# A change to a kernel

A Trainium2 kernel in raw Bass. Each change is traced through the code before it is run; then its result is given, and at the end why.

## The inputs

From the reference program:

~~~python
kernel_name = 'mk_seq_preln_d2_jaxref_r8_9fd5c4'
~~~

The reference program's inputs, by name, type and shape:

~~~text
L0_attn_hidden_states: float32 [1, 1024, 256]
L0_attn_w_qkv: float32 [256, 8192]
L0_attn_w_z: float32 [256, 4096]
L0_attn_w_b: float32 [256, 32]
L0_attn_w_a: float32 [256, 32]
L0_attn_conv_w: float32 [8192, 4]
L0_attn_dt_bias: float32 [32]
L0_attn_A_log: float32 [32]
L0_attn_norm_gamma: float32 [128]
L0_attn_w_out: float32 [4096, 256]
L0_ffn_W1: float32 [512, 256]
L0_ffn_b1: float32 [512]
L0_ffn_W2: float32 [512, 512]
L0_ffn_b2: float32 [512]
L0_ffn_W3: float32 [256, 512]
L0_ffn_b3: float32 [256]
L1_attn_Wq: float32 [256, 256]
L1_attn_bq: float32 [256]
L1_attn_Wk: float32 [256, 256]
L1_attn_bk: float32 [256]
L1_attn_Wv: float32 [256, 256]
L1_attn_bv: float32 [256]
L1_attn_Wo: float32 [256, 256]
L1_attn_bo: float32 [256]
L1_ffn_w_norm: float32 [256]
L1_ffn_w_router: float32 [256, 32]
L1_ffn_w_gate: float32 [32, 256, 176]
L1_ffn_w_up: float32 [32, 256, 176]
L1_ffn_w_down: float32 [32, 176, 256]
L1_ffn_sw_gate: float32 [256, 704]
L1_ffn_sw_up: float32 [256, 704]
L1_ffn_sw_down: float32 [704, 256]
L1_ffn_w_shared_gate: float32 [256, 1]
~~~

## The kernel

This version passes the check below. Parts that the changes do not touch are left out, as marked.

~~~python
from contextlib import ExitStack
import concourse.bass as bass
from concourse import mybir
ALU = mybir.AluOpType
ACT = mybir.ActivationFunctionType
AX_X = mybir.AxisListType.X
F32 = mybir.dt.float32
U32 = mybir.dt.uint32
P = 128
T = 1024
D = 256
KD = D // P
# ... lines 13 to 15 left out
class Alloc:
    psum_banks = None
    def __init__(self, nc, stack, stage, outer=None):
        self.nc, self.stack, self.stage, self.outer = nc, stack, stage, outer
        self.next_bank = 0
        self.sems = []
    def sb(self, name, shape, dtype=F32):
        return self.stack.enter_context(self.nc.sbuf_tensor(f"{self.stage}_{name}", shape, dtype))
    def psum(self, shape):
        first = self.next_bank
        self.next_bank += -(-int(shape[1] * (shape[2] if len(shape) > 2 else 1)) // 512)
        ap = self.psum_banks[:, first:self.next_bank].rearrange("p a b -> p (a b)")
        return ap.rearrange("p (a b) -> p a b", b=shape[2]) if len(shape) > 2 else ap
    def sem(self, name, stage=None):
        stage = stage or self.stage
        if self.outer:
            return self.outer.sem(name, stage)
        self.sems.append(self.stack.enter_context(self.nc.semaphore(f"{stage}_{name}")))
        return self.sems[-1]
    def clear_sems(self):
        with self.nc.Block() as block:
            @block.gpsimd
            def _(pool):
                for s in self.sems:
                    pool.sem_clear(s)
def bc_mid(ap, n):
    p, m = ap.shape
    return ap.unsqueeze(1).to_broadcast([p, n, m])
def bc_last(ap, n):
    p, m = ap.shape
    return ap.unsqueeze(2).to_broadcast([p, m, n])
def layernorm_transposed(nc, a, x, hT, ident, eps, prefetch=None, rms_weight=None, weight_ready=None, xn=None):
# ... lines 48 to 61 left out
    with nc.Block() as block:
# ... lines 63 to 67 left out
        def _(dve):
# ... lines 69 to 94 left out
            for u in range(4):
                dve.wait_ge(s_flip, u + 1)
                kd, half = u // 2, u % 2
                out = hT[:, kd, half * 512:(half + 1) * 512]
                src = flip[u][:].rearrange("p a b -> p (a b)")
# ... lines 100 to 111 left out
        def _(pe):
            for u in range(4):
                kd, half = u // 2, u % 2
# ... lines 115 to 119 left out
HK = 16
HD = 2
C = NT
IT = C * HD
# ... lines 124 to 126 left out
G_, NGAM, GAM, TAIL, GAMC, BETA = range(6)
NQ = 6
STEPS = range(HK + 2)
INVERT = range(0, HK)
# ... lines 131 to 133 left out
class Uses:
    def __init__(self, sem, names, steps, before=0):
        self.sem, self.names = sem, names if callable(names) else (lambda h: names)
# ... lines 137 to 141 left out
    def base(self, h):
        return self.start[h]
    def done(self, h, name):
        return self.start[h] + list(self.names(h)).index(name) + 1
    def end(self, h):
        return self.start[h + 1]
    def ahead(self, h, name):
        return self.done(h, name) - 1
QUANTA = [(c, part) for c in range(C) for part in range(3) if (c, part) != (0, 0)]
NQUANTA = len(QUANTA)
PLAN = [
    [("z0", 0)],
    [("p0", None)],
    [("k0", 1), ("p1", None)],
    [("k1", 2), ("z1", 3)],
    [("norm_q", 0)],
    [("v0", 1), ("v1", 2), ("v2", 3)],
    [("p2", None), ("decay0", 1)],
    [("p3", None), ("decay1", 2), ("decay2", 0)],
    [("decay3", 0)],
    [("kk0", 1), ("kk1", 3), ("v3", 0)],
    [("y6a", 3), ("y6b", 0), ("z2", 1)],
    [("p4", None)],
    [("p5", None), ("flip0", 0)],
    [("norm_k", 1), ("u6a", 3), ("u6b", 0)],
    [("attn0", 1), ("flip1", 2), ("y7_0", 0)],
    [("z3", 1)],
# ... lines 169 to 176 left out
BANK = {name: b for row in PLAN for name, b in row}
# ... lines 178 to 193 left out
def gated_delta(nc, x, hT, consts, d):
    with ExitStack() as stack:
        a = Alloc(nc, stack, "gdn")
        with ExitStack() as inner:
            layernorm_transposed(nc, Alloc(nc, inner, "norm1", a), x, hT, consts["ident"], EPS_LN)
        coef = a.sb("coef", [P, NQ, HK, IT])
        conv_w = a.sb("conv_w", [P, HK, 4, 4])
        gamma = a.sb("gamma", [P, 1])
        powers = a.sb("powers", [P, 2 * C])
# ... lines 203 to 211 stand in the diff
        a = Alloc(nc, stack, "gate", outer)
        w_ba = a.sb("w_ba", [P, KD, 64])
        dt_b = a.sb("dt_b", [P, 32])
        a_log = a.sb("a_log", [P, 32])
# ... lines 216 to 222 left out
        sp = a.sb("sp", [P, C, 32])
        g = a.sb("g", [P, C, 32])
        tot = a.sb("tot", [P, HK * IT])
        diff = a.sb("diff", [P, HK * IT])
        acc = a.psum([P, C, 64])
        cum = a.psum([P, 512])
        total = a.psum([P, 512])
# ... lines 230 to 235 stand in the diff
        s_in = [a.sem(f"in{i}") for i in range(5)]
        s_mm, s_v, s_a, s_cum = a.sem("mm"), a.sem("vector_step"), a.sem("scalar_step"), a.sem("cum")
        def by_head(ap):
            return ap.rearrange("p c (h e) -> p h c e", e=HD)
        def q(k):
            return coef[:, k].rearrange("p h i -> p (h i)")
        def q4(k):
            return coef[:, k].rearrange("p h (c e) -> p h c e", e=HD)
        with nc.Block() as block:
            @block.sync
            def _(sp_):
                sp_.dma_start(w_ba[:], d["w_ba"]).then_inc(s_in[0], 16)
                sp_.dma_start(dt_b[:], d["dt_bias"].to_broadcast([P, 32])).then_inc(s_in[1], 16)
                sp_.dma_start(a_log[:], d["A_log"].to_broadcast([P, 32])).then_inc(s_in[2], 16)
                sp_.dma_start(conv_w[:], d["conv_w"]).then_inc(s_in[3], 16)
                sp_.dma_start(gamma[:], d["gamma"]).then_inc(s_in[4], 16)
                sp_.wait_ge(s_bt, 1)
                sp_.dma_start(beta_dram.rearrange("(half p) t -> p half t", p=P), beta_t[:]).then_inc(s_bstore, 16)
                sp_.wait_ge(s_bstore, 16)
                by_block = beta_dram.rearrange("(h e c) (b i) -> e (c b) h i", e=HD, c=C, i=BLK)
                for e in range(HD):
# ... lines 257 to 265 stand in the diff
                pool.memset(powers[:, C:2 * C], -0.5)
                pool.memset(minus_half[:], -0.5)
            @block.tensor
            def _(pe):
                pe.wait_ge(s_in[0], 16)
                for c in range(C):
                    for kd in range(KD):
                        ins = pe.matmul(acc[:, c], hT[:, kd, c * P:(c + 1) * P], w_ba[:, kd],
# ... lines 274 to 276 left out
                rows = beta_by_e[:].rearrange("p h e c -> p (h e c)")
                for half in range(2):
                    ins = pe.transpose(turned[:, half], rows[:, half * P:(half + 1) * P], consts["ident"][:])
                ins.then_inc(s_turned, 1)
# ... lines 281 to 286 stand in the diff
                act.activation(neg_rate[:], a_log[:], ACT.Exp).then_inc(s_a, 1)
                act.wait_ge(s_v, 2)
                act.activation(e_b[:], ba[:, :, 0:32], ACT.Exp, scale=-1.0).then_inc(s_a, 1)
                act.wait_ge(s_v, 4)
                act.activation(l1[:], ay[:], ACT.Exp, scale=-1.0).then_inc(s_a, 1)
                act.wait_ge(s_v, 7)
                act.activation(ay[:], l1[:], ACT.Ln).then_inc(s_a, 1)
                act.wait_ge(s_v, 11)
                act.wait_ge(s_cum, 2)
                act.activation(q(GAM), diff[:], ACT.Exp).then_inc(s_a, 1)
                act.activation(q(GAMC), tot[:], ACT.Exp).then_inc(s_a, 1)
                act.wait_ge(s_v, 13)
                act.activation(q(TAIL), tot[:], ACT.Exp).then_inc(s_a, 1)
            @block.vector
            def _(dve):
                dve.memset(ones[:], 1.0).then_inc(s_v, 1)
                dve.wait_ge(s_mm, 1)
                dve.tensor_copy(ba[:], acc[:]).then_inc(s_v, 1)
                dve.wait_ge(s_in[1], 16)
                dve.wait_ge(s_v, 2)
                dve.tensor_tensor(y[:], ba[:, :, 32:64], bc_mid(dt_b[:], C), ALU.add).then_inc(s_v, 1)
                dve.wait_ge(s_v, 3)
                dve.scalar_tensor_tensor(ay[:], y[:], -1.0, y[:], ALU.mult, ALU.max).then_inc(s_v, 1)
                dve.wait_ge(s_a, 2)
                dve.tensor_scalar(e_b[:], e_b[:], 1.0, None, ALU.add).then_inc(s_v, 1)
                dve.wait_ge(s_v, 5)
                dve.reciprocal(q4(BETA), by_head(e_b[:])).then_inc(s_v, 1)
                dve.wait_ge(s_v, 6)
                dve.tensor_copy(beta_by_e[:], q4(BETA).rearrange("p h c e -> p h e c")).then_inc(s_beta, 1)
                dve.wait_ge(s_a, 3)
                dve.tensor_scalar(l1[:], l1[:], 1.0, None, ALU.add).then_inc(s_v, 1)
                dve.wait_ge(s_a, 4)
                dve.scalar_tensor_tensor(sp[:], y[:], 0.0, ay[:], ALU.max, ALU.add).then_inc(s_v, 1)
                dve.wait_ge(s_v, 8)
                dve.scalar_tensor_tensor(g[:], sp[:], -1.0, bc_mid(neg_rate[:], C), ALU.mult, ALU.mult).then_inc(s_v, 1)
                dve.wait_ge(s_v, 9)
                dve.tensor_copy(q4(G_), by_head(g[:])).then_inc(s_v, 1)
                dve.wait_ge(s_turned, 1)
                dve.tensor_copy(beta_t[:], turned[:, 0:2]).then_inc(s_bt, 1)
# ... lines 326 to 338 stand in the diff
    y = [a.sb(f"y{j}", [P, T]) for j in range(4)]
    kT = [a.sb(f"kT{i}", [P, T]) for i in range(3)]
    qT = [a.sb(f"qT{i}", [P, T]) for i in range(2)]
    k_tok = [a.sb(f"k_tok{i}", [P, C, P]) for i in range(2)]
    v_s = [a.sb(f"v_s{i}", [P, IT, P]) for i in range(2)]
    k_norm, q_norm = a.sb("k_norm", [P, C]), a.sb("q_norm", [P, C])
    k_root = a.sb("k_root", [P, C])
# ... lines 346 to 352 stand in the diff
    XT = a.sb("XT", [P, BLK // 2, BLK])
    tmp = a.sb("tmp", [P, BLK // 2, BLK])
    own_row = a.sb("own_row", [P, BLK // 2, BLK])
    nd = a.sb("nd", [P, BLK])
    rnd = a.sb("rnd", [P, BLK])
    cb = a.sb("cb", [P, BLK])
    Xh = a.sb("Xh", [P, IT, HALF])
    Y6, Y7 = tmp, Xh
    Uf = [a.sb(f"Uf{i}", [P, IT, P]) for i in range(2)]
    At = [a.sb(f"At{i}", [P, IT, P]) for i in range(2)]
    kd = nc.dram_tensor("kk_blocks", (C, NB, BLK, BLK), F32, kind="Internal").ap()
# ... lines 364 to 377 left out
    bank = [a.psum([P, 4, P]) for i in range(4)]
# ... lines 379 to 383 left out
    def per_head(sem, *names, before=0, steps=INVERT):
        return Uses(a.sem(sem), names, steps, before)
    full = [Uses(a.sem(f"bank{b}_full"), lambda h, b=b: bank_plan(h, b), STEPS) for b in range(4)]
    free = [Uses(a.sem(f"bank{b}_free"), lambda h, b=b: bank_plan(h, b), STEPS) for b in range(4)]
# ... lines 388 to 391 left out
    dt_ready = per_head("dt_ready", *[f"dt{c}" for c in range(C - 1)], steps=SCAN)
    og_ready = per_head("og_ready", *[f"og{c}" for c in range(C)], steps=SCAN)
    sq_ready = per_head("squares_summed", *[f"sq{c}{e}" for c in range(C) for e in range(HD)], steps=SCAN)
    pair_full = per_head("pair_full", "0", "1", "2", "3", before=4, steps=AHEAD)
    pair_base = per_head("pair_base_written", "0", "1", "2", "3", before=4, steps=AHEAD)
    conv_done = per_head("conv_tap_done", *[f"{j}{t}" for j in range(4) for t in range(3)], before=12, steps=AHEAD)
    w_in_ready = per_head("w_in_loaded", "w", before=1, steps=AHEAD)
    w_z_ready = per_head("w_z_loaded", "w", steps=SCAN)
    w_o_ready = per_head("w_o_loaded", "w", steps=FINISH)
    k_ready = per_head("keys_ready", "k", "sk", before=2, steps=AHEAD)
# ... lines 402 to 408 stand in the diff
    cb_step = per_head("block_scale_step", "nd", "rnd", "cb")
    solve_step = per_head("solve_step", "scale", "init", *[f"{o}{j}" for j in range(BLK - 1) for o in "ma"])
    xd_stored = per_head("inverse_blocks_stored", "0", "1")
    u_loaded = per_head("inverse_blocks_loaded", "0", "1", "2", "3")
    xh_ready = per_head("inverse_blocks_turned", "0", "1", "2")
    x10_ready = per_head("x10_written", "it")
    uf_ready = per_head("inverse_decayed", "0", "1")
    tail_dve = Uses(a.sem("tail_vector"), ["rqs", "rq2", "var0", "var", "fac", "ogn0", "ogn1", "ogn2", "ogn3"], FINISH)
    tail_pow = per_head("tail_pow", "it", steps=FINISH)
    s_const, s_own = a.sem("constants_ready"), a.sem("own_row_loaded")
    s_first_kk, s_first_kneg, s_first_norm, s_first_sum = (a.sem(n) for n in ("first_kk", "first_kneg", "first_norm", "first_norm_read"))
    def flat(ap):
        return ap.rearrange("p a b -> p (a b)")
    def wait(eng, use, value, times=1):
        if value > 0:
            eng.wait_ge(use.sem, value * times)
    with nc.Block() as block:
        @block.sync
        def _(sp):
            def weights(name, use, h, tile):
                sp.dma_start(tile[:], d[name][h]).then_inc(use.sem, 16)
            def key_blocks(h):
                wait(sp, blk_loaded, blk_loaded.base(h), 16)
                for b in range(NB):
                    r = slice(BLK * b, BLK * (b + 1))
                    sp.dma_start(kd[:, b].rearrange("c i j -> i c j"), kneg[h % 2][r, :, r]).then_inc(kd_stored.sem, 16)
                wait(sp, xd_stored, xd_stored.base(h), 16)
                sp.wait_ge(kd_stored.sem, kd_stored.end(h) * 16)
# ... lines 437 to 442 stand in the diff
            weights("w_in", w_in_ready, 1, w_in)
            sp.wait_ge(s_first_kneg, 2)
# ... lines 445 to 450 stand in the diff
                    wait(sp, a_full, a_full.base(h))
                    sp.wait_ge(solve_step.sem, solve_step.end(h))
                    wait(sp, u_loaded, u_loaded.base(h), 16)
                    for s in range(2):
                        sp.dma_start(xd[:, :, :, s].rearrange("k b n i -> (k b) n i"), XT[64 * s:64 * s + 64]).then_inc(xd_stored.sem, 16)
                    sp.wait_ge(xd_stored.sem, xd_stored.end(h) * 16)
                    for b in range(NB):
                        r = slice(BLK * b, BLK * (b + 1))
                        sp.dma_start(Uf[h % 2][r, :, r], xd[:, b].rearrange("k n s i -> (n s) k i")).then_inc(u_loaded.sem, 16)
                if h in AHEAD:
                    for name in ("kk0", "kk1"):
                        sp.wait_ge(free[BANK[name]].sem, free[BANK[name]].done(h, name))
                    key_blocks(h + 1)
                if h in SCAN and h < HK:
# ... lines 465 to 470 stand in the diff
                    sp.wait_ge(full[BANK["out3"]].sem, full[BANK["out3"]].done(h, "out3"))
                    weights("w_o", w_o_ready, h - 1, w_o)
        @block.tensor
        def _(pe):
            def project(u, out):
                j, half = u // 2, u % 2
                for kd_ in range(KD):
                    ins = pe.matmul(out[:, half * 512:(half + 1) * 512], w_in[:, kd_, j * P:(j + 1) * P],
                                    hT[:, kd_, half * 512:(half + 1) * 512], start=kd_ == 0, stop=kd_ == KD - 1)
# ... lines 480 to 490 left out
            def scan_quantum(h, c, part):
                old, cs = (h - 1) % 2, slice(c * P, (c + 1) * P)
                if part == 0:
                    pe.wait_ge(a_free.sem, a_free.ahead(h, f"ks{c}"))
                    pe.matmul(flat(bank_a[:, 0:2]), kT[(h - 1) % 3][:, cs], flat(S[:]), start=True, stop=True).then_inc(a_full.sem, 1)
                    pe.wait_ge(b_free.sem, b_free.ahead(h, f"qs{c}"))
                    pe.matmul(flat(bank_b[:, 0:2]), qT[old][:, cs], flat(S[:]), start=True, stop=True).then_inc(b_full.sem, 1)
                elif part == 1:
                    if c % 4 == 0:
                        pe.wait_ge(uf_ready.sem, uf_ready.base(h) - 1 + c // 4)
                    wait(pe, a_free, a_free.ahead(h, f"tx{c}"))
# ... lines 502 to 505 left out
                else:
                    pe.wait_ge(a_free.sem, a_free.done(h, f"tx{c}"))
                    wait(pe, b_free, b_free.ahead(h, f"o{c}"))
# ... lines 509 to 511 left out
                    if c < C - 1:
                        pe.wait_ge(dt_ready.sem, dt_ready.done(h, f"dt{c}"))
                        pe.matmul(flat(bank_a[:, 0:2]), k_tok[old][:, c], flat(Dt[:]), start=True, stop=True).then_inc(a_full.sem, 1)
            def product(h, name):
                u = int(name[-1]) if name[-1].isdigit() else 0
                par = h % 2
                if name.startswith("p"):
                    if u == 0:
                        pe.wait_ge(w_in_ready.sem, w_in_ready.done(h, "w") * 16)
                    if u % 2 == 0:
                        pe.wait_ge(conv_done.sem, conv_done.ahead(h, f"{u // 2}0"))
# ... lines 523 to 527 left out
                elif name == "k0":
                    pe.wait_ge(k_ready.sem, k_ready.base(h) - 1)
                elif name == "kk0":
                    pe.wait_ge(k_ready.sem, k_ready.done(h, "k"))
                elif name == "norm_k":
                    pe.wait_ge(k_ready.sem, k_ready.done(h, "sk"))
                elif name == "norm_q":
# ... lines 535 to 542 stand in the diff
                    pe.wait_ge(w_o_ready.sem, w_o_ready.done(h, "w") * 16)
                    for k in range(4):
                        pe.wait_ge(free[BANK[f"flip{k}"]].sem, free[BANK[f"flip{k}"]].done(h, f"flip{k}"))
                elif name == "y6a":
                    pe.wait_ge(xh_ready.sem, xh_ready.end(h))
                    pe.wait_ge(free[BANK["y6b"]].sem, free[BANK["y6b"]].ahead(h, "y6b"))
                elif name == "u6a":
                    pe.wait_ge(free[BANK["u6b"]].sem, free[BANK["u6b"]].ahead(h, "u6b"))
                elif name == "y7_0":
# ... lines 552 to 558 stand in the diff
                        c = 2 * u + j
                        for k in range(KD):
                            ins = pe.matmul(flat(bank[b][:, 2 * j:2 * j + 2]), hT[:, k, c * P:(c + 1) * P], w_z[:, k],
                                            start=k == 0, stop=k == KD - 1)
# ... lines 563 to 570 stand in the diff
                    for j in range(4):
                        ins = pe.transpose(bank[b][:, j], kT[h % 3][:, (4 * u + j) * P:(4 * u + j + 1) * P], ident[:])
                    ins.then_inc(full[b].sem, 1)
                elif name.startswith("v"):
                    for j in range(4):
                        c, e = 2 * u + j // 2, j % 2
                        ins = pe.transpose(bank[b][:, j], y[2 + e][:, c * P:(c + 1) * P], ident[:])
                    ins.then_inc(full[b].sem, 1)
                elif name.startswith("flip"):
                    for i in range(4):
                        ins = pe.transpose(bank[b][:, i], og[par][:, 4 * u + i], ident[:])
                    ins.then_inc(full[b].sem, 1)
                elif name.startswith("out"):
# ... lines 584 to 588 left out
                    ins.then_inc(full[b].sem, 1)
                elif name.startswith("attn"):
# ... lines 591 to 593 left out
                    ins.then_inc(full[b].sem, 1)
                elif name == "y6a":
# ... lines 596 to 600 left out
                    ia.then_inc(full[ba].sem, 1)
                    ib.then_inc(full[bb].sem, 1)
                elif name == "u6a":
# ... lines 604 to 610 left out
                    ib.then_inc(full[bb].sem, 1)
                    ia.then_inc(full[ba].sem, 1)
                elif name.startswith("y7"):
# ... lines 614 to 616 left out
                    ins.then_inc(full[b].sem, 1)
                elif name.startswith("u7"):
# ... lines 619 to 623 left out
                    ins.then_inc(full[b].sem, 1)
# ... lines 625 to 644 left out
        def _(act):
            def conv_base(j, head, out, fulls):
                act.wait_ge(pair_full.sem, fulls)
                act.activation(y[j][:], out, ACT.Copy, scale=conv_w[:, head, j, 3:4]).then_inc(pair_base.sem, 1)
# ... lines 649 to 651 left out
            def key_squares(h, before):
                act.wait_ge(k_ready.sem, before)
# ... lines 654 to 670 left out
            def squares(h, c):
# ... lines 672 to 674 left out
                for e in range(HD):
                    wait(act, sq_ready, sq_ready.ahead(h, f"sq{c}{e}"))
                    act.activation(junk[:], og[(h - 1) % 2][:, c * HD + e], ACT.Square,
                                   accum_out=ms[:, c * HD + e:c * HD + e + 1]).then_inc(sq_ready.sem, 1)
# ... lines 679 to 684 stand in the diff
                        if j == 1:
                            act.wait_ge(full[BANK["norm_q"]].sem, full[BANK["norm_q"]].done(h, "norm_q"))
                        elif j >= 2:
# ... lines 688 to 694 stand in the diff
                    if u == 0:
                        wait(act, og_ready, og_ready.base(h))
# ... lines 697 to 706 stand in the diff
                    act.activation(flat(Y6[32:64]), flat(bank[b][:])[32:64], ACT.Copy).then_inc(free[b].sem, 1)
                elif name == "y6b":
                    act.activation(flat(Y6[96:128]), flat(bank[b][:])[96:128], ACT.Copy).then_inc(free[b].sem, 1)
                elif name == "u6a":
                    mine = flat(bank[b][:]).rearrange("p (i n) -> p i n", n=BLK)
                    act.activation(Xh[32:64, :, 0:32], mine[32:64], ACT.Copy).then_inc(x10_ready.sem, 1)
                    act.activation(Uf[par][0:32, :, 32:64], mine[0:32], ACT.Copy).then_inc(free[b].sem, 1)
                elif name == "u6b":
                    mine = flat(bank[b][:]).rearrange("p (i n) -> p i n", n=BLK)
                    act.activation(Uf[par][64:96, :, 96:128], mine[64:96], ACT.Copy).then_inc(free[b].sem, 1)
                elif name.startswith("y7"):
                    act.activation(flat(Y7[64:128, 8 * u:8 * u + 8]), flat(bank[b][:])[64:128], ACT.Copy).then_inc(free[b].sem, 1)
                elif name.startswith("u7"):
                    mine = flat(bank[b][:]).rearrange("p (e c n) -> p e c n", e=HD, n=HALF)
                    dst = Uf[par][:].rearrange("p (e c) i -> p e c i", e=HD)
                    act.activation(dst[0:64, :, 4 * u:4 * u + 4, 64:128], mine[0:64], ACT.Copy).then_inc(free[b].sem, 1)
            def activations(h, k):
                if h in INVERT:
                    conv = conv_done.base(h)
                    if k == 0:
                        act.wait_ge(conv_done.sem, conv - 6)
                        wait(act, b_full, b_full.base(h))
# ... lines 729 to 735 left out
                if h in AHEAD:
                    if k == AT["keys"]:
                        wait(act, a_full, a_full.base(h))
# ... lines 739 to 745 left out
            for u in range(2):
                act.wait_ge(s_first_kk, u + 1)
                act.activation(flat(kneg[0][:, 4 * u:4 * u + 4]), pair[:, 512 * u:512 * u + 512], ACT.Copy, scale=-1.0).then_inc(s_first_kneg, 1)
# ... lines 749 to 758 left out
        def _(dve):
# ... lines 760 to 767 left out
            def scan_quantum(h, c, part):
# ... lines 769 to 778 left out
                else:
# ... lines 780 to 800 left out
                    else:
                        dve.tensor_tensor(mine, bank_b[:, 0:2], O1[:], ALU.add).then_inc(b_free.sem, 1)
                    dve.wait_ge(b_free.sem, b_free.done(h, f"o{c}"))
                    dve.tensor_tensor(mine, mine, gate, ALU.mult).then_inc(og_ready.sem, 1)
            def block_scales(h):
                dve.wait_ge(blk_loaded.sem, blk_loaded.end(h) * 16)
                wait(dve, solve_step, solve_step.base(h))
                diag = flat(A0[:])[:, 0:BLK * BLK:BLK + 1]
                dve.tensor_scalar(nd[:], diag, -1.0, EPS, ALU.mult, ALU.add).then_inc(cb_step.sem, 1)
# ... lines 810 to 812 left out
                dve.tensor_tensor(cb[:], rnd[:], beta_rows[:, h], ALU.mult).then_inc(cb_step.sem, 1)
            def turn_blocks(h):
                dve.wait_ge(u_loaded.sem, u_loaded.end(h) * 16)
# ... lines 816 to 819 left out
            def decay_inverse(h, u):
                b = BANK[f"u7_{u}"]
                dve.wait_ge(free[b].sem, free[b].done(h, f"u7_{u}"))
                part = Uf[h % 2][:].rearrange("p (e c) i -> p e c i", e=HD)[:, :, 4 * u:4 * u + 4]
                mine = Dm[:].rearrange("p (c e) i -> p e c i", e=HD)[:, :, 4 * u:4 * u + 4]
                dve.tensor_tensor(part, part, mine, ALU.mult).then_inc(uf_ready.sem, 1)
            def norm_factors(h):
                dve.wait_ge(tail_pow.sem, tail_pow.done(h, "it"))
                dve.tensor_tensor(fac[:].rearrange("p (c e) -> p c e", e=HD), rs[:].rearrange("p (c e) -> p c e", e=HD),
                                  bc_last(rqs[:], HD), ALU.mult).then_inc(tail_dve.sem, 1)
            def normalize(h, u):
# ... lines 831 to 833 left out
                dve.tensor_tensor(mine, mine, bc_last(fac[:, 4 * u:4 * u + 4], P), ALU.mult).then_inc(tail_dve.sem, 1)
            def evacuate(h, name):
                par, b = h % 2, BANK[name]
                u = int(name[-1]) if name[-1].isdigit() else 0
                if name in ("k0", "k1"):
                    dve.wait_ge(full[b].sem, full[b].done(h, name))
                    dve.tensor_copy(flat(k_tok[par][:, 4 * u:4 * u + 4]), flat(bank[b][:])).then_inc(free[b].sem, 1)
                elif name == "norm_k":
                    dve.wait_ge(full[b].sem, full[b].done(h, name))
                    dve.wait_ge(k_root_ready.sem, k_root_ready.base(h))
                    dve.tensor_scalar(k_norm[:], bank[b][:, 0, 0:C], EPS, None, ALU.add).then_inc(free[b].sem, 1)
                elif name == "norm_q":
                    dve.wait_ge(full[b].sem, full[b].done(h, name))
                    wait(dve, q_root_ready, q_root_ready.base(h))
                    dve.tensor_scalar(q_norm[:], bank[b][:, 0, 0:C], EPS, None, ALU.add).then_inc(free[b].sem, 1)
                elif name.startswith("v"):
                    if u == 0:
                        dve.wait_ge(k_root_ready.sem, k_root_ready.base(h))
                    dve.wait_ge(full[b].sem, full[b].done(h, name))
                    dve.tensor_tensor(v_s[par][:, 4 * u:4 * u + 4].rearrange("p (c e) i -> p c (e i)", e=HD),
                                      bank[b][:].rearrange("p (c e) i -> p c (e i)", e=HD),
                                      bc_last(k_root[:, 2 * u:2 * u + 2], HD * P), ALU.mult).then_inc(free[b].sem, 1)
                elif name.startswith("out"):
# ... lines 857 to 862 stand in the diff
                    for j in range(4):
                        it = 2 * (4 * u + j)
                        ins = dve.tensor_tensor(At[par][:, it:it + 2], bc_mid(bank[b][:, j], 2), Dm[:, it:it + 2], ALU.mult)
                    ins.then_inc(free[b].sem, 1)
            def variance(h):
                dve.wait_ge(q_root_ready.sem, q_root_ready.done(h - 2, "it"))
                dve.tensor_scalar(rqs[:], q_root[h % 2][:], float(P) ** -0.5, None, ALU.mult).then_inc(tail_dve.sem, 1)
                dve.wait_ge(tail_dve.sem, tail_dve.done(h, "rqs"))
                dve.tensor_tensor(rq2[:], rqs[:], rqs[:], ALU.mult).then_inc(tail_dve.sem, 1)
                dve.wait_ge(tail_dve.sem, tail_dve.done(h, "rq2"))
                dve.wait_ge(sq_ready.sem, sq_ready.end(h - 1))
                dve.tensor_tensor(var[:].rearrange("p (c e) -> p c e", e=HD), ms[:].rearrange("p (c e) -> p c e", e=HD),
                                  bc_last(rq2[:], HD), ALU.mult).then_inc(tail_dve.sem, 1)
                dve.wait_ge(tail_dve.sem, tail_dve.done(h, "var0"))
                dve.tensor_scalar(var[:], var[:], 1.0 / P, EPS, ALU.mult, ALU.add).then_inc(tail_dve.sem, 1)
# ... lines 878 to 881 left out
            for j in range(4):
                for t in range(3):
                    conv_tap(j, t, 0, first_pairs[j], j + 1, 3 * j + t)
                if j == 1:
# ... lines 886 to 891 stand in the diff
                        scan_quantum(h, *QUANTA[k])
                    if h in FINISH:
                        if k == AT["variance"]:
                            variance(h)
# ... lines 896 to 899 left out
                    if k == AT["turn"] and h in INVERT:
# ... lines 901 to 905 left out
                    if h in AHEAD:
                        for j, t in TAPS.get(k, ()):
                            conv_tap(j, t, h + 1, pair, pair_base.done(h, str(j)), conv_done.ahead(h, f"{j}{t}"))
                    if k in INVERSE and h in INVERT:
                        decay_inverse(h, INVERSE.index(k))
            for u in range(4):
                b = BANK[f"out{u}"]
# ... lines 913 to 929 stand in the diff
                pool.wait_ge(cb_step.sem, cb_step.done(h, "cb"))
                pool.tensor_tensor(A0[:], A0[:], bc_mid(cb[:], BLK), ALU.mult).then_inc(solve_step.sem, 1)
                wait(pool, xd_stored, xd_stored.base(h), 16)
                pool.tensor_tensor(XT[:], own_row[:], bc_mid(cb[:], BLK // 2), ALU.mult).then_inc(solve_step.sem, 1)
                for j in range(BLK - 1):
                    n, m = j // 2 + 1, BLK - 1 - j
                    pool.wait_ge(solve_step.sem, solve_step.ahead(h, f"m{j}"))
                    pool.tensor_tensor(tmp[:, 0:n, 0:m], bc_last(XT[:, 0:n, j], m), bc_mid(A0[:, j, j + 1:BLK], n),
# ... lines 938 to 946 stand in the diff
            for h in STEPS:
                if h in INVERT:
                    b = BANK["norm_q"]
                    pool.wait_ge(free[b].sem, free[b].done(h, "norm_q"))
                    pool.tensor_tensor(q_root[h % 2][:], q_norm[:], powers[:, C:2 * C], ALU.pow).then_inc(q_root_ready.sem, 1)
# ... lines 952 to 963 stand in the diff
                    b = BANK["u6a"]
                    pool.wait_ge(full[b].sem, full[b].done(h, "u6a"))
                    eliminate(h + 1)
F1 = 512
NF = F1 // P
def perceptron(nc, x, hT, consts, d, load_experts):
    with ExitStack() as stack:
        a = Alloc(nc, stack, "mlp")
# ... lines 972 to 978 left out
        loaded = {n: a.sem(f"{n}_loaded") for n in names}
        def prefetch(sp):
            for n in names:
                src = d[f"mlp_{n}"]
                sp.dma_start(tiles[n][:], src.to_broadcast([P, D]) if n == "b3" else src).then_inc(loaded[n], 16)
# ... lines 984 to 987 left out
        bank = [a.psum([P, 512]) for i in range(4)]
# ... lines 989 to 991 left out
        with nc.Block() as block:
            @block.tensor
            def _(pe):
                pe.wait_ge(loaded["w1"], 16)
                for n, (l, half, f) in enumerate(units):
# ... lines 997 to 1000 left out
                    if l == 1 and f == 0:
                        pe.wait_ge(s_relu, NF * (half + 1))
                    src, w, nk = (hT, w1, KD) if l == 0 else (h[0], w2, NF)
# ... lines 1004 to 1035 left out
NH = 4
DH = D // NH
def attention(nc, x, hT, consts, d):
    ident = consts["ident"]
    with ExitStack() as stack:
# ... lines 1041 to 1046 left out
        def prefetch(sp):
            for n in names:
                src = d[f"attn_{n}"]
# ... lines 1050 to 1065 left out
        bank = [score[0][:, 0:512], score[1][:, 0:512], flip[0][:].rearrange("p a b -> p (a b)"), mix[:]]
        s_full, s_qk, s_v = a.sem("proj_ready"), a.sem("qk_written"), a.sem("v_written")
# ... lines 1068 to 1103 left out
        rows = [(hh, t) for hh in range(NH) for t in range(NT)]
# ... lines 1105 to 1189 left out
        with nc.Block() as block:
            @block.tensor
            def _(pe):
                for u in range(4):
                    f, half = u // 2, u % 2
# ... lines 1195 to 1208 left out
            def _(act):
                for u in range(4):
                    f, half = u // 2, u % 2
# ... lines 1212 to 1225 left out
TOPK = 4
# ... lines 1227 to 1232 left out
def mixture(nc, x, hT, consts, d, w_gu, gu_loaded, buf, ybuf, s_zeroed, out):
    ident = consts["ident"]
    with ExitStack() as stack:
# ... lines 1236 to 1240 left out
        rows = a.sb("rows", [P, NT * TOPK], U32)
# ... lines 1242 to 1249 left out
        def prefetch(sp):
            for n in names:
                src = d[f"moe_{n}"]
# ... lines 1253 to 1263 left out
def route_and_share(nc, a, x, hT, consts, xn, w_r, iota, loaded, sw_gu, sw_down, rows, wv, buf, s_zeroed):
    N = NT * TOPK
    before_, ones = consts["before"], a.sb("ones", [P, P])
# ... lines 1267 to 1290 left out
    s_lg, s_ones, s_r, s_e = a.sem("logits_ready"), a.sem("ones_ready"), a.sem("routing_step"), a.sem("exp_step")
# ... lines 1292 to 1295 left out
    with nc.Block() as block:
# ... lines 1297 to 1349 left out
        def _(dve):
            def hidden(n):
                half, f = units[n]
# ... lines 1353 to 1424 left out
def experts(nc, a, consts, d, w_gu, gu_loaded, buf, ybuf):
    ident = consts["ident"]
    be = [a.sb(f"be{i}", [P, D]) for i in range(UN)]
# ... lines 1428 to 1590 left out
def combine(nc, a, x, rows, wv, ybuf, out):
# ... lines 1592 to 1595 left out
    with nc.Block() as block:
        @block.gpsimd
        def _(pool):
            for n in range(NT * TOPK):
                if n >= NB:
                    pool.wait_ge(s_sum, n - NB + 1)
                pool.indirect_dma_start(out=yg[n % NB][:], out_offset=None, in_=ybuf,
                                        in_offset=bass.IndirectOffsetOnAxis(ap=rows[:, n:n + 1], axis=0)).then_inc(s_g[n % NB], 16)
        @block.vector
        def _(dve):
            for n in range(NT * TOPK):
# ... lines 1607 to 1610 left out
                dve.scalar_tensor_tensor(x[:, t], yg[n % NB][:], wv[:, n:n + 1], x[:, t], ALU.mult, ALU.add).then_inc(s_sum, 1)
        @block.sync
        def _(sp):
            o = out.rearrange("a (t p) n -> p (a t) n", p=P)
            for t in range(NT):
# ... lines 1616 to 1627 stand in the diff
    zeros = a.sb("zeros", [P, D])
    s_const = [a.sem(f"const_{n}_loaded") for n in CONSTS]
    with nc.Block() as block:
        @block.sync
        def _(sp):
            sp.dma_start(x[:], d["x"].rearrange("(t p) n -> p t n", p=P)).then_inc(s_x, 16)
            for n, s in zip(CONSTS, s_const):
                sp.dma_start(consts[n][:], d[n]).then_inc(s, 16)
# ... lines 1636 to 1645 left out
def program(nc, d, out, stages=4):
    with ExitStack() as stack:
        a = Alloc(nc, stack, "main")
        Alloc.psum_banks = stack.enter_context(nc.psum_tensor("psum_banks", [P, 8, 512], F32))
        x = a.sb("x", [P, NT, D])
        hT = a.sb("hT", [P, KD, T])
        buf = nc.dram_tensor("expert_rows", (E * CAP, D), F32, kind="Internal").ap()
        ybuf = nc.dram_tensor("expert_out", (E * CAP, D), F32, kind="Internal").ap()
        s_zeroed = a.sem("expert_rows_zeroed")
        consts = load_constants(nc, a, d, x, buf, s_zeroed)
        gated_delta(nc, x, hT, consts, d)
        w_gu = a.sb("w_gu", [P, E, KD, 2 * FE])
        gu_loaded = [a.sem(f"w_gu{i}_loaded") for i in range(4)]
# ... lines 1659 to 1674 left out
                sp.wait_ge(s_out, 16)
def shape_constants():
    import numpy as np
    j, i = np.indices((P, P))
# ... lines 1679 to 1685 stand in the diff
    def rows(w):
        w = np.asarray(w)
        return w.reshape(w.shape[0] // P, P, -1).transpose(1, 0, 2)
    out = {"x": np.asarray(inp["L0_attn_hidden_states"]).reshape(T, D)}
    w = rows(inp["L0_attn_w_qkv"])
    q, k, v = w[..., :2048], w[..., 2048:4096], w[..., 4096:]
    q, k = (m.reshape(P, KD, HK, P) for m in (q, k))
    v = v.reshape(P, KD, HK, 2 * P)
    out["w_in"] = np.concatenate([k, q, v], -1).transpose(2, 0, 1, 3)
# ... lines 1695 to 1734 left out
~~~

## The check

Each version is built for the chip and then run in the instruction-level simulator with its race detector on. The run must end, and the outputs must be finite and agree with the reference within bounds. A version can fail by a data race, a semaphore race, a deadlock, NaN or inf, wrong values, a read of memory that it has not written, or a refusal by the build. The simulator fills memory that was never written with NaN and refuses most reads of bytes that still belong to an earlier tile.

## Change 1, to the kernel above

~~~diff
--- before.py
+++ after.py
@@ -203,9 +203,9 @@
         minus_half = a.sb("minus_half", [P, IT])
         beta_rows = a.sb("beta_rows", [P, HK, BLK])
         S = a.sb("S", [P, HD, P])
-        gate_coefficients(nc, a, hT, consts, d, coef, conv_w, gamma, powers, minus_half, beta_rows)
+        cum_rows = gate_coefficients(nc, a, hT, consts, d, coef, conv_w, gamma, powers, minus_half, beta_rows)
         with ExitStack() as inner:
-            heads(nc, Alloc(nc, inner, "heads", a), x, hT, consts, d, coef, conv_w, gamma, powers, minus_half, S, beta_rows)
+            heads(nc, Alloc(nc, inner, "heads", a), x, hT, consts, d, coef, conv_w, gamma, powers, minus_half, S, beta_rows, cum_rows)
         a.clear_sems()
 def gate_coefficients(nc, outer, hT, consts, d, coef, conv_w, gamma, powers, minus_half, beta_rows):
     with ExitStack() as stack:
@@ -230,6 +230,9 @@
         turned = a.psum([P, 4, P])
         beta_by_e = a.sb("beta_by_e", [P, HK, HD, C])
         beta_t = a.sb("beta_t", [P, 2, P])
+        cum_t = a.sb("cum_t", [P, 2, 2, P])
+        cum_dram = nc.dram_tensor("cum_dram", (2, HK * IT, P), F32, kind="Internal").ap()
+        s_cturned, s_ct, s_cstore = a.sem("cum_turned"), a.sem("cum_turned_copied"), a.sem("cum_stored")
         beta_dram = nc.dram_tensor("beta_dram", (HK * HD * C, P), F32, kind="Internal").ap()
         s_beta, s_turned, s_bt = a.sem("beta_regrouped"), a.sem("beta_turned"), a.sem("beta_turned_copied")
         s_bstore, s_bload = a.sem("beta_stored"), a.sem("beta_rows_loaded")
@@ -257,9 +260,13 @@
                     for s in range(2):
                         p0 = 64 * s + 32 * e
                         sp_.dma_start(beta_rows[p0:p0 + 32], by_block[e]).then_inc(s_bload, 16)
+                sp_.wait_ge(s_ct, 2)
+                for sign in range(2):
+                    sp_.dma_start(cum_dram[sign].rearrange("(half p) t -> p half t", p=P), cum_t[:, sign]).then_inc(s_cstore, 16)
                 sp_.wait_ge(s_in[3], 16)
                 sp_.wait_ge(s_in[4], 16)
                 sp_.wait_ge(s_bload, 64)
+                sp_.wait_ge(s_cstore, 32)
             @block.gpsimd
             def _(pool):
                 pool.memset(powers[:, 0:C], 0.5)
@@ -281,6 +288,10 @@
                 pe.wait_ge(s_v, 10)
                 pe.matmul(cum[:, 0:HK * IT], consts["upto"][:], q(G_), start=True, stop=True).then_inc(s_cum, 1)
                 pe.matmul(total[:, 0:HK * IT], ones[:], q(G_), start=True, stop=True).then_inc(s_cum, 1)
+                pe.wait_ge(s_v, 11)
+                for half in range(2):
+                    ins = pe.transpose(turned[:, 2 + half], diff[:, half * P:(half + 1) * P], consts["ident"][:])
+                ins.then_inc(s_cturned, 1)
             @block.scalar
             def _(act):
                 act.wait_ge(s_in[2], 16)
@@ -326,13 +337,17 @@
                 dve.wait_ge(s_cum, 2)
                 dve.tensor_copy(tot[:], total[:, 0:HK * IT])
                 dve.tensor_copy(diff[:], cum[:, 0:HK * IT]).then_inc(s_v, 1)
+                dve.wait_ge(s_cturned, 1)
+                dve.tensor_copy(cum_t[:, 0], turned[:, 2:4]).then_inc(s_ct, 1)
+                dve.tensor_scalar(cum_t[:, 1], turned[:, 2:4], -1.0, None, ALU.mult).then_inc(s_ct, 1)
                 dve.wait_ge(s_a, 6)
                 dve.tensor_scalar(q(NGAM), q(GAM), -1.0, None, ALU.mult).then_inc(s_v, 1)
                 dve.wait_ge(s_v, 11)
                 dve.tensor_tensor(tot[:], tot[:], diff[:], ALU.subtract).then_inc(s_v, 1)
                 dve.wait_ge(s_a, 7)
-def heads(nc, a, x, hT, consts, d, coef, conv_w, gamma, powers, minus_half, S, beta_rows):
-    ident, upto, after = consts["ident"], consts["upto"], consts["after"]
+        return cum_dram
+def heads(nc, a, x, hT, consts, d, coef, conv_w, gamma, powers, minus_half, S, beta_rows, cum_rows):
+    ident, upto = consts["ident"], consts["upto"]
     w_in = a.sb("w_in", [P, KD, 4 * P])
     w_z = a.sb("w_z", [P, KD, HD * P])
     w_o = a.sb("w_o", [P, HD, D])
@@ -346,7 +361,9 @@
     q_root = [a.sb(f"q_root{i}", [P, C]) for i in range(2)]
     ones_col = a.sb("ones_col", [P, 1])
     z = a.sb("z", [P, C, HD * P])
-    gU = [a.sb(f"gU{g}", [P, 4, P]) for g in range(4)]
+    row_from = [a.sb(f"row_from{i}", [P, 4, P]) for i in range(2)]
+    row_to = [a.sb(f"row_to{i}", [P, 4, P]) for i in range(2)]
+    limit = a.sb("limit", [P, P])
     Dm = a.sb("Dm", [P, IT, P])
     kneg = [a.sb(f"kneg{i}", [P, C, P]) for i in range(2)]
     A0 = a.sb("A0", [P, BLK, BLK])
@@ -402,7 +419,8 @@
     act_ready = per_head("silu_ready", "q", "sq", "v0", "v1")
     k_root_ready = per_head("key_root_ready", "it", before=1, steps=AHEAD)
     q_root_ready = per_head("query_root_ready", "it")
-    gu_ready = per_head("g_columns_ready", "0", "1", "2", "3")
+    rows_loaded = per_head("gate_rows_loaded", "to", "from")
+    s_ones, s_limit = a.sem("rows_of_ones"), a.sem("limit_written")
     dm_ready = per_head("decay_masked", "0", "1", "2", "3")
     kd_stored = per_head("kk_blocks_stored", "0", "1", "2", "3")
     blk_loaded = per_head("kk_blocks_loaded", "0", "1", "2", "3")
@@ -437,6 +455,10 @@
                 for g in range(4):
                     sp.dma_start(A0[32 * g:32 * g + 32].rearrange("p i j -> p (i j)"),
                                  kd.rearrange("c b i j -> (c b) (i j)")).then_inc(blk_loaded.sem, 16)
+            def gate_rows(h):
+                for sign, rows in enumerate([row_to, row_from]):
+                    src = cum_rows[sign, IT * h:IT * (h + 1)].rearrange("(g s) t -> g s t", g=4)
+                    sp.dma_start(rows[h % 2][sign:P:32], src).then_inc(rows_loaded.sem, 16)
             sp.dma_start(w_in[:], d["w_in"][0]).then_inc(w_in_ready.sem, 16)
             sp.dma_start(own_row[:], d["own_row"]).then_inc(s_own, 16)
             sp.wait_ge(pair_full.sem, 4)
@@ -445,6 +467,9 @@
             key_blocks(0)
             weights("w_z", w_z_ready, 0, w_z)
             weights("w_o", w_o_ready, 0, w_o)
+            sp.wait_ge(s_ones, 4)
+            gate_rows(0)
+            gate_rows(1)
             sp.wait_ge(s_const, 1)
             for h in STEPS:
                 if h in INVERT:
@@ -465,6 +490,8 @@
                     sp.wait_ge(full[BANK["z3"]].sem, full[BANK["z3"]].done(h, "z3"))
                     weights("w_z", w_z_ready, h, w_z)
                 if h + 2 < HK:
+                    sp.wait_ge(full[BANK["decay3"]].sem, full[BANK["decay3"]].done(h, "decay3"))
+                    gate_rows(h + 2)
                     sp.wait_ge(pair_full.sem, pair_full.done(h, "3"))
                     weights("w_in", w_in_ready, h + 2, w_in)
                 if h in FINISH and h <= HK:
@@ -535,8 +562,11 @@
                     pe.wait_ge(act_ready.sem, act_ready.done(h, "sq"))
                 elif name == "v0":
                     pe.wait_ge(act_ready.sem, act_ready.done(h, "v1"))
-                elif name.startswith("decay"):
-                    pe.wait_ge(gu_ready.sem, gu_ready.done(h, str(u)))
+                elif name == "decay0":
+                    pe.wait_ge(rows_loaded.sem, rows_loaded.end(h) * 16)
+                    for g in range(1, 4):
+                        more = free[BANK[f"decay{g}"]]
+                        wait(pe, more, more.ahead(h, f"decay{g}"))
                 elif name.startswith("flip"):
                     pe.wait_ge(tail_dve.sem, tail_dve.done(h, f"ogn{u}"))
                 elif name == "out0":
@@ -552,7 +582,7 @@
                     pe.wait_ge(x10_ready.sem, x10_ready.done(h, "it"))
                 elif name == "u7_0":
                     pe.wait_ge(free[BANK["u6b"]].sem, free[BANK["u6b"]].done(h, "u6b"))
-                if name not in ("y6b", "u6b"):
+                if name not in ("y6b", "u6b", "decay1", "decay2", "decay3"):
                     wait(pe, free[b], free[b].ahead(h, name))
                 if name.startswith("z"):
                     for j in range(2):
@@ -563,8 +593,13 @@
                     ins.then_inc(full[b].sem, 1)
                 elif name.startswith("kk"):
                     key_products(bank[b], u, kT[(h + 1) % 3]).then_inc(full[b].sem, 1)
-                elif name.startswith("decay"):
-                    pe.matmul(flat(bank[b][:]), after[:], flat(gU[u][:]), start=True, stop=True).then_inc(full[b].sem, 1)
+                elif name == "decay0":
+                    for s in range(4):
+                        for g in range(4):
+                            r, out = slice(32 * g, 32 * g + 2), bank[BANK[f"decay{g}"]]
+                            ins = pe.matmul(out[:, s], row_from[par][r, s], row_to[par][r, s], start=True, stop=True)
+                            if s == 3:
+                                ins.then_inc(full[BANK[f"decay{g}"]].sem, 1)
                 elif name.startswith("norm"):
                     norms(bank[b][:, 0], y[int(name == "norm_q")]).then_inc(full[b].sem, 1)
                 elif name.startswith("k"):
@@ -679,6 +714,11 @@
             def evacuate(h, name):
                 par, b = h % 2, BANK[name]
                 u = int(name[-1]) if name[-1].isdigit() else 0
+                if name.startswith("decay"):
+                    act.wait_ge(free[b].sem, free[b].done(h, name))
+                    part = flat(Dm[:, 4 * u:4 * u + 4])
+                    act.activation(part, part, ACT.Exp).then_inc(dm_ready.sem, 1)
+                    return
                 if name.startswith("p"):
                     if u % 2:
                         j = u // 2
@@ -688,7 +728,7 @@
                             act.wait_ge(full[BANK["v3"]].sem, full[BANK["v3"]].done(h, "v3"))
                         conv_base(j, h + 1, pair[:], pair_full.done(h, str(j)))
                     return
-                if not (name[0] in "zuy" or name[:2] in ("kk", "fl", "de")):
+                if not (name[0] in "zuy" or name[:2] in ("kk", "fl")):
                     return
                 act.wait_ge(full[b].sem, full[b].done(h, name))
                 if name.startswith("z"):
@@ -697,10 +737,6 @@
                     act.activation(z[:, 2 * u:2 * u + 2].rearrange("p a b -> p (a b)"), flat(bank[b][:]), ACT.Silu).then_inc(free[b].sem, 1)
                 elif name.startswith("kk"):
                     act.activation(flat(kneg[1 - par][:, 4 * u:4 * u + 4]), flat(bank[b][:]), ACT.Copy, scale=-1.0).then_inc(free[b].sem, 1)
-                elif name.startswith("decay"):
-                    if u == 0:
-                        wait(act, uf_ready, uf_ready.base(h))
-                    act.activation(flat(Dm[:, 4 * u:4 * u + 4]), flat(bank[b][:]), ACT.Exp).then_inc(free[b].sem, 1)
                 elif name.startswith("flip"):
                     act.activation(flat(ogT[:, 4 * u:4 * u + 4]), flat(bank[b][:]), ACT.Copy, scale=gamma[:]).then_inc(free[b].sem, 1)
                 elif name == "y6a":
@@ -857,6 +893,9 @@
                     dve.wait_ge(full[b].sem, full[b].done(h, name))
                     xs = flat(x[:, 2 * u:2 * u + 2])
                     dve.tensor_tensor(xs, xs, flat(bank[b][:]), ALU.add).then_inc(free[b].sem, 1)
+                elif name.startswith("decay"):
+                    dve.wait_ge(full[b].sem, full[b].done(h, name))
+                    dve.tensor_tensor(Dm[:, 4 * u:4 * u + 4], bank[b][:], bc_mid(limit[:], 4), ALU.min).then_inc(free[b].sem, 1)
                 elif name.startswith("attn"):
                     dve.wait_ge(full[b].sem, full[b].done(h, name))
                     dve.wait_ge(dm_ready.sem, dm_ready.done(h, str(2 * u + 1)))
@@ -886,6 +925,7 @@
                     dve.wait_ge(s_first_norm, 1)
                     dve.tensor_scalar(k_norm[:], pair[:, 0:C], EPS, None, ALU.add).then_inc(s_first_sum, 1)
             block_scales(0)
+            dve.wait_ge(s_limit, 1)
             for h in STEPS:
                 for k in range(NQUANTA):
                     if h in SCAN:
@@ -913,17 +953,6 @@
                 dve.wait_ge(free[b].sem, free[b].done(HK + 1, f"out{u}"))
         @block.gpsimd
         def _(pool):
-            def columns_of_g(h, g):
-                if h:
-                    b = BANK[f"decay{g}"]
-                    pool.wait_ge(full[b].sem, full[b].done(h - 1, f"decay{g}"))
-                src = coef[:, G_, h, 4 * g:4 * g + 4]
-                pool.tensor_tensor(gU[g][:], bc_mid(upto[:], 4), bc_last(src, P), ALU.mult).then_inc(gu_ready.sem, 1)
-            def mask_decay(h, g):
-                b = BANK[f"decay{g}"]
-                pool.wait_ge(free[b].sem, free[b].done(h, f"decay{g}"))
-                part = Dm[:, 4 * g:4 * g + 4]
-                pool.tensor_tensor(part, part, bc_mid(upto[:], 4), ALU.mult).then_inc(dm_ready.sem, 1)
             def key_root():
                 pool.tensor_tensor(k_root[:], k_norm[:], powers[:, 0:C], ALU.pow).then_inc(k_root_ready.sem, 1)
             def eliminate(h):
@@ -938,9 +967,11 @@
                                        ALU.mult).then_inc(solve_step.sem, 1)
                     pool.wait_ge(solve_step.sem, solve_step.done(h, f"m{j}"))
                     pool.tensor_tensor(XT[:, 0:n, j + 1:BLK], XT[:, 0:n, j + 1:BLK], tmp[:, 0:n, 0:m], ALU.add).then_inc(solve_step.sem, 1)
+            for i in range(2):
+                pool.memset(row_from[i][:], 1.0).then_inc(s_ones, 1)
+                pool.memset(row_to[i][:], 1.0).then_inc(s_ones, 1)
+            pool.tensor_scalar(limit[:], upto[:], 1e30, -1e30, ALU.mult, ALU.add).then_inc(s_limit, 1)
             pool.wait_ge(s_own, 16)
-            for g in range(4):
-                columns_of_g(0, g)
             pool.wait_ge(s_first_sum, 1)
             key_root()
             eliminate(0)
@@ -952,12 +983,7 @@
                 if h in FINISH:
                     pool.wait_ge(tail_dve.sem, tail_dve.done(h, "var"))
                     pool.tensor_tensor(rs[:], var[:], minus_half[:], ALU.pow).then_inc(tail_pow.sem, 1)
-                if h in INVERT:
-                    for g in range(4):
-                        mask_decay(h, g)
                 if h in AHEAD:
-                    for g in range(4):
-                        columns_of_g(h + 1, g)
                     b = BANK["norm_k"]
                     pool.wait_ge(free[b].sem, free[b].done(h, "norm_k"))
                     key_root()
@@ -1616,12 +1642,11 @@
                 sp.wait_ge(s_sum, TOPK * (t + 1))
                 sp.dma_start(o[:, t], x[:, t]).then_inc(s_out, 16)
             sp.wait_ge(s_out, 16 * NT)
-CONSTS = ["ident", "upto", "after", "before"]
+CONSTS = ["ident", "upto", "before"]
 def load_constants(nc, a, d, x, buf, s_zeroed):
     consts = {
         "ident": a.sb("ident", [P, P]),
         "upto": a.sb("upto", [P, P]),
-        "after": a.sb("after", [P, P]),
         "before": a.sb("before", [P, P]),
     }
     s_x, s_zero = a.sem("x_loaded"), a.sem("zero_row_ready")
@@ -1679,7 +1704,7 @@
     p, n, r = np.indices((P, BLK // 2, BLK))
     own = r == 2 * n + p // HALF
     f = np.float32
-    return {"ident": np.eye(P, dtype=f), "upto": (j <= i).astype(f), "after": (j > i).astype(f), "before": (j < i).astype(f),
+    return {"ident": np.eye(P, dtype=f), "upto": (j <= i).astype(f), "before": (j < i).astype(f),
             "own_row": own.astype(f)}
 def layouts(inp):
     import numpy as np
~~~

### Trace

1. The diff, hunk by hunk.
 - `gated_delta`: takes `cum_rows` back from `gate_coefficients` and hands it to `heads`.
 - Gate allocations: `cum_t` [128,2,2,128], DRAM `cum_dram` (2,256,128), three semaphores.
 - Gate sync: two stores on `s_cstore`, final wait 32.
 - Gate PE: two transposes of `diff` into `turned[:, 2:4]`.
 - Gate DVE: copies and negates `turned[:, 2:4]` into `cum_t`.
 - `heads` tiles: four `gU` go; two `row_from`, two `row_to` and `limit` come.
 - `heads` semaphores: `gu_ready` goes; `rows_loaded`, `s_ones`, `s_limit` come.
 - Sync: `gate_rows(h)` for heads 0 and 1, then for h+2.
 - PE: `decay0` now issues 16 matmuls for all four decay products; `decay1` to `decay3` lose their own waits and bodies.
 - ACT: decay becomes an in-place Exp on `Dm`. DVE: decay evacuation by `min` with `limit`.
 - Pool: `columns_of_g` and `mask_decay` go; memsets and `limit` come.
 - `after` leaves the constants.

2. Gate counts. `s_v` goes memset 1, ba 2, y 3, ay 4, e_b 5, BETA 6, l1 7, sp 8, g 9, G_ 10, diff 11. PE's `pe.wait_ge(s_v, 11)` therefore sees `diff`, which DVE writes after `s_cum` 2, and PE has issued both matmuls before that wait. DVE then waits `s_cturned`, which PE raises with no further dependence. No cycle.

3. Does the transpose into `turned[:, 2 + half]` meet DVE's read of `turned[:, 0:2]` in the same bank? That read, `dve.tensor_copy(beta_t[:], turned[:, 0:2])`, precedes the diff copy on DVE's in-order queue, and PE waits for the diff copy. Afterwards DVE reads columns 2:4 only after `s_cturned`. Ordered.

4. Store. `cum_t[:, sign]` is [128, 2, 128]; the DRAM view `p half t` has the same shape. Sync waits `s_ct` 2 before both, then `s_cstore` 32, the total of both, so no partial count is used. The block ends before `heads` reads the rows.

5. Values. `cum[t] = sum of g[k], k <= t`. Row 32g of `row_to` holds cum and row 32g+1 holds 1; row 32g of `row_from` holds 1 and row 32g+1 holds -cum. The product gives cum[t]-cum[m], equal to the old `after`/`upto` sum over m<k<=t. `limit` is 0 where `upto` is 1 and -1e30 elsewhere, so `min` then Exp gives the masked decay, zero outside. The values would be right if the products landed in separate places.

6. Operand rules. The slices start at partitions 0, 32, 64, 96 with two rows, legal row tiles. The DMA with partition step 32 steps in dim 0. DVE's `min` has one PSUM tensor input and one SBUF input. `limit` is written by Pool and DVE waits `s_limit` 1; the ones are waited for by `sp.wait_ge(s_ones, 4)`. Space in `heads`: 8 KiB leaves as `gU`, 8 KiB comes as rows, and `limit` takes what `after` gave back.

7. Semaphore `rows_loaded`: two names per head, so PE for head 0 waits 2*16 = 32. `gate_rows(0)` and `gate_rows(1)` are issued back to back, four DMAs, total 64. Can the 32 be reached before head 0's two DMAs have landed? The Trainium skill's DMA page says that completion is not FIFO per issuing engine, and that increments of a later DMA in flight on the same semaphore can fill an earlier DMA's count. No wait on `rows_loaded` stands between the calls; later, `gate_rows(h + 2)` waits only for `decay3` of head h, which says nothing about head h+1's load. So a semaphore race is possible on this wait.

8. Now the PE banks. `PLAN` is not touched by the diff. It gives `("decay0", 1)`, `("decay1", 2)`, `("decay2", 0)`, `("decay3", 0)`, and `BANK` takes these numbers. Is one bank per decay product available, as the new loop assumes? No: decay2 and decay3 share bank 0. In the old code that was sound because decay3 was a separate later product, issued after decay2 had been evacuated.

9. Waits of the new `decay0` at h = 0: first `rows_loaded` 32, then for g = 1, 2, 3 `wait(pe, more, more.ahead(h, f"decay{g}"))`.
 - g = 1: bank 2, everything before decay1 there, which is k1, already issued; DVE evacuates it.
 - g = 2: bank 0, everything before decay2 (norm_q precedes it in the plan); DVE evacuates norm_q.
 - g = 3: bank 0, `ahead(0, "decay3")` is `done - 1`. Bank 0's plan has decay2 immediately before decay3, so this value includes the release of decay2. (`bank_plan` itself is left out, but `full[b]` and `free[b]` take their names from it per bank, and `BANK` puts both names in bank 0.)

10. Who releases decay2? DVE: `dve.wait_ge(full[b].sem, full[b].done(h, name))`, then the `min` with `.then_inc(free[b].sem, 1)`. Who raises `full[0]` for decay2? Only the new loop in `decay0`, at `if s == 3: ins.then_inc(full[BANK[f"decay{g}"]].sem, 1)`, which stands after the g = 3 wait on the same PE queue. PE waits for DVE's release of decay2; that release waits for PE's decay2. No other engine increments `free[0]` for decay2: the ACT decay branch now raises `dm_ready`, and Pool's mask is gone. The cycle does not depend on timing.

11. Could an extra count on `free[0]` open the wait? The next bank 0 tile, v3, needs its own PE product, queued after decay0, so nothing runs ahead to supply it. Even if the wait passed, `bank[0][:, s]` would be written by g = 2 and then by g = 3, losing decay2, from two row tiles into one bank. Either way the shared bank is fatal.

12. Remaining places. ACT's Exp waits `free[b]` done, so it follows DVE's write of `Dm`; `attn` waits `dm_ready`. The old wait on `uf_ready` before overwriting `Dm` is dropped, but DVE itself both reads `Dm` in `decay_inverse` and now writes it, and between the two it waits on its own later `b_free` increment in the next step's `scan_quantum`, which covers that read. `variance`, `norm_k` and `eliminate` keep their waits.

13. Weighing. Two faults stand. The `rows_loaded` count can be met by another head's increments, and PE executes that wait just before the bank waits, so a detector may name it first. The bank 0 cycle occurs on every schedule in the very first head: PE stops at the wait for decay3's turn in bank 0, and DVE stops at decay0, whose product stands behind that wait. The certain one ranks first, so the forecast is that the run will stop in a deadlock, with the semaphore race as the alternative.

Verdict before the run: it deadlocks (chance of passing: 3 in 100).

### Result

The version failed with a semaphore race.

~~~text
SemaphoreRace: PE (I-900) waits for semaphore $158 heads_gate_rows_loaded >= 32, which can be met by SP (I-326) (incremented it to 16), SP (I-327) (incremented it to 32) and also by SP (I-328) (incremented it to 48), SP (I-329) (incremented it to 64): on hardware the wait may pass after either.
~~~

## Trying a fix

Step 7 found the race: $158 is `rows_loaded`, I-900 is PE's wait for 32, I-326 and I-327 are head 0's loads, and I-328 and I-329 are head 1's. Each set must follow the previous set's completion. Step 10's bank 0 cycle needs a fourth bank.

~~~diff
--- before.py
+++ after.py
@@ -159,5 +159,5 @@
     [("p2", None), ("decay0", 1)],
     [("p3", None), ("decay1", 2), ("decay2", 0)],
-    [("decay3", 0)],
+    [("decay3", 3)],
     [("kk0", 1), ("kk1", 3), ("v3", 0)],
     [("y6a", 3), ("y6b", 0), ("z2", 1)],
@@ -457,4 +457,5 @@
                                  kd.rearrange("c b i j -> (c b) (i j)")).then_inc(blk_loaded.sem, 16)
             def gate_rows(h):
+                wait(sp, rows_loaded, rows_loaded.base(h), 16)
                 for sign, rows in enumerate([row_to, row_from]):
                     src = cum_rows[sign, IT * h:IT * (h + 1)].rearrange("(g s) t -> g s t", g=4)
~~~

Every load for a head is now issued after all counts of earlier heads have arrived, so PE's 32 can mean only head 0. With decay3 in bank 3, behind v2 and before kk1, the four row tiles write four banks and no wait needs a decay release from the same group. No space is added. The risk is the left-out schedule: likely v1 and v2 are evacuated beside v0, and the dropped Pool waits might have ordered something unseen. Chance of passing: 85 in 100.

The patched version passed the check.

The run confirms the two edits together, not on a chip; neither was tested alone. The added wait cures the race, but "must follow the previous set's completion" is too strong: one semaphore per row buffer would also do. It gives up the overlap of head 0's and head 1's loads. Moving decay3 to bank 3 keeps the grouped products. The remark on v1 and v2 being evacuated beside v0 guessed at left-out lines. The move to bank 3 also rests on `bank_plan` and on the order of the evacuations, which are left out.

## Why change 1 failed

The deciding rule is in the Trainium skill's DMA page: completion is not FIFO per issuing engine, so two DMAs in flight on one semaphore can meet a wait meant for the first. Before the change the wait in front of these products counted no DMA: Pool alone raised `gu_ready`, with each `gU` it wrote. A chip could be harmed too, once the bank 0 cycle is out of the way: `decay0` could read rows still holding the memset 1.0 or half landed.

The trace in hindsight. Step 13 went wrong, in the ranking. It ranked by certainty and not by which wait comes first. The code gives that order: `pe.wait_ge(rows_loaded.sem, rows_loaded.end(h) * 16)` precedes the `more` waits on the same queue, and all four loads are issued without needing head 0's decay. The run named that wait, as step 13 itself had allowed it might.

The bank 0 cycle of steps 8 to 10 follows from the printed lines if `bank_plan`, which is left out, keeps the order of `PLAN`, though no run shows it. The patched version lacks it, since decay0 to decay3 now have banks 1, 2, 0 and 3.

Step 9 is imprecise: bank 1's wait for decay0 is the later `wait(pe, free[b], free[b].ahead(h, name))`, which it omits. It also names only k1 before decay1 in bank 2, where `PLAN` puts `("v1", 2)` between the two; v1 is issued earlier as well, so the conclusion for g = 1 stands.

To carry over. When a change prefetches two buffers with DMAs on one counting semaphore, check whether a wait for the first buffer's count can be filled by the second's increments. Rank a race at a wait ahead of a deadlock whose blocking wait comes later on the same queue, if the increments that race are issued without needing anything behind the deadlock.
